# A change to a kernel

A Trainium2 kernel in raw Bass. Each change is traced through the code before it is run; then its result is given, and at the end why.

## The inputs

The reference program's inputs, by name, type and shape:

~~~text
x: float32 [3125, 64]
src: int32 [100000]
dst: int32 [100000]
edge_attr_32: float32 [100000, 32]
edge_attr_64: float32 [100000, 64]
L0_gnn_W1: float32 [5, 64, 128]
L0_gnn_b1: float32 [5, 128]
L0_gnn_W2: float32 [5, 128, 64]
L0_gnn_b2: float32 [5, 64]
L0_gnn_We1: float32 [5, 32, 64]
L0_gnn_be1: float32 [5, 64]
L0_gnn_We2: float32 [5, 64, 64]
L0_gnn_be2: float32 [5, 64]
L0_gnn_res_w: float32 [5]
L0_gnn_dot_scale: float32 [5]
L0_gnn_ln_g: float32 [5, 64]
L0_gnn_ln_b: float32 [5, 64]
L1_gnn_weight: float32 [64, 64]
L1_gnn_bias: float32 [64]
L2_gnn_l1_wq: float32 [64, 128]
L2_gnn_l1_bq: float32 [128]
L2_gnn_l1_wk: float32 [64, 128]
L2_gnn_l1_bk: float32 [128]
L2_gnn_l1_wv: float32 [64, 128]
L2_gnn_l1_bv: float32 [128]
L2_gnn_l1_ws: float32 [64, 64]
L2_gnn_l1_bs: float32 [64]
L2_gnn_l2_wq: float32 [64, 128]
L2_gnn_l2_bq: float32 [128]
L2_gnn_l2_wk: float32 [64, 128]
L2_gnn_l2_bk: float32 [128]
L2_gnn_l2_wv: float32 [64, 128]
L2_gnn_l2_bv: float32 [128]
L2_gnn_l2_ws: float32 [64, 64]
L2_gnn_l2_bs: float32 [64]
~~~

## The kernel

This version passes the check below. Parts that the changes do not touch are left out, as marked.

~~~python
from contextlib import ExitStack
import concourse.bass as bass
from concourse import mybir
ALU = mybir.AluOpType
ACT = mybir.ActivationFunctionType
F32 = mybir.dt.float32
BF16 = mybir.dt.bfloat16
I32 = mybir.dt.int32
# ... lines 9 to 14 stand in the diff
D = 64
E = 100000
DA = 32
LAYERS = 5
HEADS = 2
W = -(-N // P)
NP = W * P
TAIL = N - (W - 1) * P
EP = 125
ET = E // EP
GT = 8
QUAD = 4
TILES = -(-((E + W * W * (P - 1)) // P + W * (QUAD - 1)) // 32) * 32
NG = TILES // GT
U = 4
TRIPS = NG // U
IDS = D + LAYERS * D
ROW = IDS + 2
# ... lines 33 to 38 left out
JB = 4
IB = ET // JB
CC = 20
NCHUNK = IB // CC
CS = 8
SR = 4
QT = IB // CS
# ... lines 46 to 53 left out
G_LAG, S_LAG = 1, 5
RING = 4
PAIRS = NG + 8
# ... lines 57 to 59 left out
NQ = TILES // QUAD
# ... lines 61 to 64 left out
    def __init__(self, eng, sem, base=0):
        self.eng, self.sem, self.base, self.n = eng, sem, base, 0
# ... lines 67 to 70 left out
def graph_kernel(nc, x_in, src_in, dst_in, a32_in, a64_in, w1_in, b1_in, w2_in, b2_in, we1_in, be1_in,
                 we2_in, be2_in, resw_in, dots_in, lng_in, lnb_in, gw_in, gb_in, conv_in, out):
    with ExitStack() as ctx:
        def sb(name, shape, dt=F32):
            return ctx.enter_context(nc.sbuf_tensor(name, shape, dt))
        def sem(name):
            return ctx.enter_context(nc.semaphore(name))
        def dram(name, shape, dt=F32):
            return nc.dram_tensor(name, shape, dt, kind="Internal").ap()
# ... lines 80 to 86 stand in the diff
        iotap = sb("iotap", [P, 1])
        ident = sb("ident", [P, P])
# ... lines 89 to 92 left out
        offs = sb("offs", [1, TILES], I32)
        deg = sb("deg", [P, 2, W])
# ... lines 95 to 102 stand in the diff
        cols = sb("cols", [P, 4])
        scale = sb("scale", [P, 1])
# ... lines 105 to 107 left out
        BIG = 46976
        big = sb("big", [P, BIG])
        def carver(at=0):
            at = [at]
            def carve(*shape, dt=F32):
                n = 1
                for s in shape:
                    n *= s
                words = -(-n * {F32: 4, I32: 4, U32: 4, BF16: 2, U16: 2, U8: 1}[dt] // 4)
                v = big[:, at[0]:at[0] + words]
                at[0] += words
                assert at[0] <= BIG, (at[0], BIG)
                if dt != F32:
                    v = v.bitcast(dt)
                if len(shape) == 2:
                    v = v.rearrange("p (a b) -> p a b", a=shape[0])
                if len(shape) == 3:
                    v = v.rearrange("p (a b c) -> p a b c", a=shape[0], b=shape[1])
                return v
            carve.at = at
            return carve
        carve = carver()
# ... lines 130 to 134 left out
        after = carver(b_base)
# ... lines 136 to 144 left out
        kw = carve(ET)
# ... lines 146 to 169 stand in the diff
        pjv = carve(4)
        pj_i = carve(4, dt=I32)
        fj_i = carve(P, dt=I32)
# ... lines 173 to 179 stand in the diff
        cum = carve(2, W)
# ... lines 181 to 186 left out
        gio = carve(TILES)
# ... lines 188 to 194 stand in the diff
        cnt_base = b_base + 3 * ET + 2 * ET + 4 * ET
# ... lines 196 to 200 left out
        carve = carver(b_base)
        cmat = carve(W * W * P, dt=U16)
        rowst = carve(RING, GT, 2)
# ... lines 204 to 211 stand in the diff
        carve = carver()
# ... lines 213 to 216 left out
        xT = carve(NP)[0:D, :]
# ... lines 218 to 225 stand in the diff
        msg = carve(2, 512)
        res = carve(2, 512)
        parts = carve(RING, 3, 512, dt=BF16)
        hot = carve(RING, GT * P, dt=BF16)
# ... lines 230 to 232 left out
        carve = carver(c_base)
# ... lines 234 to 250 left out
        def bank(b, n=1):
            return ps[:, b * 512:(b + n) * 512]
# ... lines 253 to 256 left out
        pG = [pA, pB, pC, pD]
# ... lines 258 to 274 left out
        lhot_made = sem("lhot_made")
# ... lines 276 to 296 left out
        row_loaded = [sem(f"row_loaded{r}") for r in range(RING)]
        row_pooled = [sem(f"row_pooled{r}") for r in range(RING)]
        cmat_zeroed = sem("cmat_zeroed")
        ids_masked = sem("ids_masked")
        hots_ready = sem("hots_ready")
# ... lines 302 to 309 stand in the diff
        deg_ready = sem("deg_ready")
# ... lines 311 to 320 left out
        tab_hi = sem("tab_hi")
        tab_res = sem("tab_res")
# ... lines 323 to 329 stand in the diff
        m_ready = sem("m_ready")
        hi_ready = sem("hi_ready")
# ... lines 332 to 338 stand in the diff
        mask_done = sem("mask_done")
        mask_stored = sem("mask_stored")
        lnc_free = sem("lnc_free")
        scattered = sem("scattered")
# ... lines 343 to 372 left out
        PE, DVE, SP = mybir.EngineType.PE, mybir.EngineType.DVE, mybir.EngineType.SP
        POOL, SCALAR = mybir.EngineType.Pool, mybir.EngineType.Activation
        SP_SHARE, POOL_SHARE, ACT_SHARE = (0, 3), (3, 6), (6, 8)
        SOFT = 16 * (POOL_SHARE[1] - POOL_SHARE[0])
        HARD = 16 * GT - SOFT
        CLAMPED = "the table was clamped when it was made on the chip"
        def hold(eng):
            eng.nop(nofuse=True)
        def nodes(t):
            return t.rearrange("(w p) f -> p w f", p=P)
        def flat(t):
            return t.rearrange("p w f -> p (w f)")
# ... lines 385 to 388 left out
        def each(v, n):
            return v.unsqueeze(1).to_broadcast([v.shape[0], n, v.shape[1]])
# ... lines 391 to 394 left out
        class Step:
            def __init__(self, t, r):
                self.t, self.r = t, r
            def lag(self, k):
                return Step(self.t + (self.r - k) // U, (self.r - k) % U)
            @property
            def known(self):
                return isinstance(self.t, int)
            @property
            def i(self):
                return self.t * U + self.r
            def live(self, k=0):
                g = self.lag(k)
                return not g.known or 0 <= g.i < NG
        def steps(eng, body, aside=None):
# ... lines 410 to 418 left out
            for i in range(NG, NG + S_LAG):
                body(Step(i // U, i % U))
        def past(i, k):
# ... lines 422 to 448 stand in the diff
            sp.dma_start(dst_i[0:EP, :], dst_in.rearrange("(p t) -> p t", p=EP)).then_inc(ids_loaded, 16)
            a64_v = a64_in.rearrange("(p t) f -> p t f", p=EP)
            a32_v = a32_in.rearrange("(p t) f -> p t f", p=EP)
            def load_stage(t, j):
                tiles = bass.ds(j * IB + t * CS, CS)
                sp.dma_start(stage[0:EP, j, :, 0:D], a64_v[:, tiles, :]).then_inc(stage_loaded[j], 16)
                sp.dma_start(attr[0:EP, j, :, :], a32_v[:, tiles, :]).then_inc(attr_loaded[j], 16)
# ... lines 456 to 477 left out
            def load_keys(t, j):
                r = j % 2
                own = bass.ds(j * QT + t, 1)
# ... lines 481 to 509 left out
            for j in range(JB):
                sp.wait_ge(rows_sent[j], QT * 16 * CS)
            sp.wait_ge(tail_zeroed, 16)
            barrier(sp, "sorted")
            def store_unpacked(t, r):
                i = t * U + r
                sp.wait_ge(ohs_kept, i * 2 + 2)
                hold(sp)
                sp.dma_start(ohsD[bass.ds(i, 1)].rearrange("o p f -> (o p) f"), ohsT[:, r % 2, :]).then_inc(unpacked_stored[r % 2], 16)
                sp.wait_ge(hots_ready, i * 2 + 2)
# ... lines 520 to 533 stand in the diff
            cm = cmat.rearrange("p (w f) -> p w f", w=W)
            for a in range(0, W, 5):
                sp.dma_start(cntD[a:a + 5].rearrange("w p f -> p w f"), cm[:, a:a + 5, :]).then_inc(cmat_stored, 16)
            for k in range(2):
                sp.wait_ge(unpacked_stored[k], NG // 2 * 16)
            for r in range(RING):
                sp.wait_ge(dst_stored[r], TRIPS * 16)
# ... lines 541 to 543 left out
# ... lines 544 to 576 stand in the diff
                    v = v[bass.ds(l, 1)]
# ... lines 578 to 612 left out
        def _(pool):
# ... lines 614 to 620 left out
# ... lines 621 to 627 stand in the diff
            chain(pool.affine_select(out=ident[:, :], in_=ident[:, :], compare_op=ALU.not_equal, fill=1.0, base=0,
                                     pattern=[[-1, P]], channel_multiplier=1))
            pool.tensor_copy(identb[:, :], ident[:, :])
            pool.tensor_copy(iota1b[:, :], iota1[:, :])
            chain(pool.affine_select(out=tri, in_=tri, compare_op=ALU.is_gt, fill=0.0, base=0,
                                     pattern=[[-1, P]], channel_multiplier=1))
# ... lines 634 to 645 left out
            pool.memset(cmat.bitcast(F32)[:, half:], 0.0).then_inc(cmat_zeroed, 1)
            def mask_ids(t, r):
                i = t * U + r
                pool.wait_ge(row_loaded[r], t * HARD + HARD)
                pool.wait_ge(row_pooled[r], t * SOFT + SOFT)
                if past(i, 2):
                    pool.wait_ge(hots_ready, i * 2 - 2)
                    hold(pool)
                span = bass.ds(i * GT, GT)
# ... lines 655 to 691 stand in the diff
                    pool.dma_start(cload[k % RAW], cntD[bass.ds(l * MASKS + k, 1)].rearrange("o p f -> (o p) f")).then_inc(c_loaded, 16)
                def keep(k):
                    pool.dma_start(maskD[bass.ds(l * MASKS + k, 1)].rearrange("o p f -> (o p) f"), lnc[k % RAW]).then_inc(mask_stored, 16)
# ... lines 695 to 725 left out
        def _(act):
# ... lines 727 to 751 left out
            def stage_ids(t, j):
                tiles = bass.ds(j * IB + t * CS, CS)
# ... lines 754 to 782 left out
            def keep(t, r):
                i = t * U + r
                if past(i, 2):
# ... lines 786 to 806 stand in the diff
# ... lines 807 to 809 left out
            def root(nth):
                act.wait_ge(var_ready, nth)
                act.activation(st[:, 4, :], st[:, 3, :], ACT.Sqrt).then_inc(root_ready, 1)
            def copy_turned(first):
                for k, (a, b) in enumerate(CHUNKS):
                    act.wait_ge(n_turned, first + (k + 1))
# ... lines 816 to 824 stand in the diff
                    act.wait_ge(m_ready, base + g.i + 1)
                    if not g.known or g.i >= RING:
                        act.wait_ge(scattered, base + g.lag(RING).i + 1)
                    if positive:
                        act.activation(parts[:, g.r, 0, :], msg[:, g.r % 2, :], ACT.Relu).then_inc(hi_ready, 1)
                    else:
                        act.copy(parts[:, g.r, 0, :], msg[:, g.r % 2, :]).then_inc(hi_ready, 1)
            def middle(s, base):
                if s.live(3):
                    g = s.lag(3)
# ... lines 835 to 847 stand in the diff
# ... lines 848 to 913 left out
        def _(pe):
# ... lines 915 to 938 left out
            def turn_attr(t, j):
# ... lines 940 to 943 left out
                own = attr[0:EP, j, :, :].rearrange("p c f -> p (c f)")
# ... lines 945 to 947 left out
            def look_up(t, j):
                i = t * JB + j
                pe.wait_ge(lhot_made, i + 1)
# ... lines 951 to 958 stand in the diff
                n = P if p < 2 else D
                if past(at, 1):
                    pe.wait_ge(e_biased, at)
# ... lines 962 to 965 left out
            def edge_down(t, j, p):
                i = t * JB + j
                n = P if p < 2 else D
                for h in range(2 if p < 2 else 1):
# ... lines 970 to 972 left out
                    to = bank(4 + h)[0:EP, :]
# ... lines 974 to 976 left out
                    tiles = [(h, c) for c in range(4)] if p < 2 else [(k, c) for k in range(2) for c in range(4)]
# ... lines 978 to 1008 left out
            def count_group(t, r):
                i = t * U + r
                for h in range(2):
# ... lines 1012 to 1018 stand in the diff
                        last = pe.matmul(bank(4 + (r % 2) * 2 + h)[:, j * P:(j + 1) * P], ohD[:, r, m, :], ohS[:, r % 2, m, :], start=True, stop=True)
# ... lines 1020 to 1026 left out
            pe.wait_ge(ohs_kept, NG * 2)
            pe.matmul(bank(0)[:, 0:W], onesf, degin[:, :], start=True, stop=True).then_inc(total_made, 1)
            barrier(pe, "unpacked")
            def turn(src, first):
                for k, (a, b) in enumerate(CHUNKS):
                    if k >= 2:
                        pe.wait_ge(n_copied, first + (k - 1))
# ... lines 1034 to 1036 left out
                    last.then_inc(n_turned, 1)
# ... lines 1038 to 1061 stand in the diff
                                             start=False, stop=False, skip_group_check=True)
                    last.then_inc(scattered, 1)
            with pe.Fori(0, LAYERS) as l:
# ... lines 1065 to 1082 left out
                    last.then_inc(n_down, 1)
# ... lines 1084 to 1101 stand in the diff
            turn(t2, LAYERS * NCH)
# ... lines 1103 to 1173 left out
        def _(dve):
# ... lines 1175 to 1189 left out
            for s in range(NCHUNK):
                if s >= 2:
                    dve.wait_ge(counted, s - 1)
                for j in range(JB):
# ... lines 1194 to 1200 stand in the diff
            chain(dve.tensor_scalar(pj_i[:, 2:3], pj_i[:, 0:1], 31, None, ALU.bitwise_and))
# ... lines 1202 to 1236 left out
            dve.tensor_copy(tabT[:, 0, :], init)
# ... lines 1238 to 1243 stand in the diff
            bc(dve.scalar_tensor_tensor(be2v[0:3, :], be2h[0:3, :], step2[0:3, 0:1], be2r[0:3, :], ALU.mult, ALU.add))
# ... lines 1245 to 1250 left out
            def leaky(t, j, p):
                i = t * JB + j
                at = i * 3 + p
                n = P if p < 2 else D
                dve.wait_ge(e_biased, at + 1)
# ... lines 1256 to 1258 left out
                dve.scalar_tensor_tensor(hid[0:n, k, :, :], hb[0:n, k, :, :], 0.1, hb[0:n, k, :, :], ALU.mult, ALU.max).then_inc(e_act, 1)
            def find_slots(t, j):
                i = t * JB + j
                r = j % 2
                base = j * IB + t * CS
# ... lines 1264 to 1270 stand in the diff
                    last = dve.scalar_tensor_tensor(junk[0:EP, c * EP:(c + 1) * EP], keyb[0:EP, r, c * EP:(c + 1) * EP], key[0:EP, bass.ds(base + c, 1)],
                                                    tri[0:EP, 0:EP], ALU.is_equal, ALU.mult, accum_out=rank[0:EP, bass.ds(base + c, 1)])
                last.then_inc(ranked, 1)
                leaky(t, j, 0)
# ... lines 1275 to 1281 stand in the diff
                tiles = bass.ds(base, CS)
                dve.tensor_tensor(slotf[0:EP, tiles], rank[0:EP, tiles], first[0:EP, tiles], ALU.add).then_inc(slot_ready, 1)
# ... lines 1284 to 1312 left out
            dve.wait_ge(acc_summed, 1)
# ... lines 1314 to 1320 stand in the diff
            chain(dve.tensor_scalar(valid, tmpk, iotap[:, 0:1], None, ALU.is_gt))
# ... lines 1322 to 1327 left out
            kv_i, kw_i, kc_i = ki
            chain(dve.tensor_copy(kv_i, tmpk[0:1, :]))
# ... lines 1330 to 1345 stand in the diff
            dve.wait_ge(cmat_zeroed, 1)
            dve.memset(onesf, 1.0)
            def one_hots(t, r, m):
# ... lines 1349 to 1355 left out
                dve.tensor_scalar(ohS[:, r % 2, m, :], iota1b[:, :], idm[:, r % 2, m:m + 1], None, ALU.is_equal)
# ... lines 1357 to 1372 stand in the diff
                one_hots(0, 0, m)
            for r in range(U):
                count_tiles(0, r)
            with dve.Fori(1, TRIPS - 1) as t:
                for r in range(U):
# ... lines 1378 to 1388 stand in the diff
            chain(dve.tensor_reduce(total[:, 0:1], bank(0)[:, 0:W], AX_X, ALU.add))
# ... lines 1390 to 1400 left out
            def norm(ch, to, affine, nth):
# ... lines 1402 to 1406 left out
                dve.tensor_scalar(st[:, 3, :], st[:, 2, :], 1.0 / D, LN_EPS, ALU.mult, ALU.add).then_inc(var_ready, 1)
                dve.wait_ge(root_ready, nth)
                ch(dve.reciprocal(st[:, 5, :], st[:, 4, :]))
                ch(dve.tensor_tensor(to, t1, over(st[:, 5, :], D), ALU.mult))
                if affine:
                    ch(dve.tensor_tensor(to, to, each(rowb[:, 1, :], W), ALU.mult))
                    ch(dve.tensor_tensor(to, to, each(rowb[:, 2, :], W), ALU.add))
# ... lines 1414 to 1422 stand in the diff
                    dve.wait_ge(gathered, base + g.i + 1)
                    if not g.known or g.i >= 2:
                        dve.wait_ge(res_ready, base + g.lag(2).i + 1)
                    got = pG[g.r][:, :]
                    if kind == "edge":
                        dve.wait_ge(edge_loaded[g.r], (nth * TRIPS + g.t) * HARD + HARD)
                        dve.wait_ge(edge_pooled[g.r], (nth * TRIPS + g.t) * SOFT + SOFT)
                        dve.tensor_tensor(msg[:, g.r % 2, :], got, edge[:, g.r, :, :].rearrange("p c f -> p (c f)"), ALU.mult).then_inc(m_ready, 1)
# ... lines 1431 to 1455 left out
            with dve.Fori(0, LAYERS) as l:
                dve.wait_ge(weights, l * (16 * WEIGHT_DMAS) + 16 * WEIGHT_DMAS)
                def node_act(k):
# ... lines 1459 to 1462 left out
                    dve.scalar_tensor_tensor(hidn[:, k % 2, 0:n], hbn[:, k % 2, 0:n], 0.1, hbn[:, k % 2, 0:n], ALU.mult, ALU.max).then_inc(n_act, 1)
                node_act(0)
                for k, (a, b) in enumerate(CHUNKS):
# ... lines 1466 to 1468 left out
                    dve.tensor_tensor(tab[:, a:b, :], pAB[k % 2][:, 0:(b - a) * D].rearrange("p (w f) -> p w f", w=b - a),
# ... lines 1470 to 1475 stand in the diff
                def fix_counts(k, c):
# ... lines 1477 to 1496 left out
            norm(chain, x, False, LAYERS + 1)
# ... lines 1498 to 1503 stand in the diff
# ... lines 1504 to 1506 left out
            for k, (a, b) in enumerate(CHUNKS):
                dve.wait_ge(n_down, LAYERS * NCH + k + 1)
                dve.tensor_copy(flat(tab[:, a:b, :]), pAB[k % 2][:, 0:(b - a) * D]).then_inc(tab_ready, 1)
# ... lines 1510 to 1614 left out
~~~

## The check

Each version is built for the chip and then run in the instruction-level simulator with its race detector on. The run must end, and the outputs must be finite and agree with the reference within bounds. A version can fail by a data race, a semaphore race, a deadlock, NaN or inf, wrong values, a read of memory that it has not written, or a refusal by the build. The simulator fills memory that was never written with NaN and refuses most reads of bytes that still belong to an earlier tile.

## Change 1, to the kernel above

~~~diff
--- before.py
+++ after.py
@@ -9,6 +9,7 @@
 U32 = mybir.dt.uint32
 U16 = mybir.dt.uint16
 U8 = mybir.dt.uint8
+F8 = mybir.dt.float8e4
 AX_X = mybir.AxisListType.X
 P = 128
 N = 3125
@@ -80,7 +81,7 @@
         rows = dram("rows", (ROWS, ROW))
         keyT = dram("keyT", (ET, EP))
         blkT = dram("blkT", (ET, EP), BF16)
-        ohsD = dram("ohsD", (NG, P, GT * P), BF16)
+        ohsD = dram("ohsD", (NG, P, GT * P), U8)
         ohdD = dram("ohdD", (NG, P, GT * P), BF16)
         maskD = dram("maskD", (W, P, NP))
         cntD = dram("cntD", (W, P, NP), U16)
@@ -95,8 +96,9 @@
         degin = sb("degin", [P, W])
         excess = sb("excess", [P, 2])
         vq = sb("vq", [P, NQ])
-        pairs = sb("pairs", [1, PAIRS, GT], I32)
-        bucket = sb("bucket", [1, TILES], I32)
+        pairs = sb("pairs", [1, PAIRS, GT // 2], I32)
+        vtab = sb("vtab", [1, NQ], I32)
+        bucket = sb("bucket", [1, TILES // 2], I32)
         st = sb("st", [P, 8, W])
         w1 = sb("w1", [D, 2 * D])
         w2 = sb("w2", [2 * D, D])
@@ -146,24 +148,28 @@
         key = carve(ET)
         blk = carve(ET)
         cnt = carve(IB, W)
-        tabT = carve(IB + 1, W)
         shared = carve.at[0]
         ohv = [carve(JB * CC, 32, dt=BF16) for _ in range(2)]
         ohw = [carve(JB * CC, W + 1, dt=BF16) for _ in range(2)]
         carve = carver(shared)
         keyb = carve(2, CS * EP)
         blkb = carve(2, CS * EP, dt=BF16)
-        lhot = carve(2, CS * EP)
+        lhot = carve(2, CS * EP + 4, dt=BF16)
+        tabh = carve(IB + 1, 2, W, dt=BF16)
         keyS = carve(len(KEYS), EP)
         blkS = carve(len(KEYS), EP + 1, dt=BF16)
         stage = carve(SR, CS, ROW)
         attr = carve(SR, CS, DA)
         sidx = carve(SR, CS, dt=U32)
+        late = carve.at[0]
         slotf = carve(ET)
         rank = carve(ET)
         first = carve(ET)
         junk = carve(TILES)
-        junk2 = carve(CS, W)
+        junk2 = carve(CS, 2 * W)
+        tmpk = carve(TILES)
+        assert carve.at[0] - late >= (IB + 1) * W
+        tabT = big[:, late:late + (IB + 1) * W].rearrange("p (i w) -> p i w", w=W)
         tri = carve(P)
         ones = carve(P)
         fjv = carve(2, P)
@@ -173,7 +179,7 @@
         sumj = carve(P)
         prej = carve(P)
         vtri = carve(P)
-        wid = carve(W)
+        wid = carve(2 * W)
         csum = carve(W)
         nn = carve(2, W)
         nn_i = carve(W, dt=I32)
@@ -188,7 +194,6 @@
         flat_cnt = cnt.rearrange("p i w -> p (i w)")
         acc3 = [flat_cnt[:, k * TILES:(k + 1) * TILES] for k in range(3)]
         acc4 = junk
-        tmpk = carve(TILES)
         oft = big[:, b_base:b_base + TILES]
         ki = [big[0:1, shared + k * TILES:shared + (k + 1) * TILES].bitcast(I32) for k in range(3)]
         assert 3 * TILES <= 5 * CS * EP
@@ -204,8 +209,9 @@
         idm = carve(2, 2 * GT)
         ohS = carve(2, GT, P, dt=BF16)
         ohD = carve(RING, GT, P, dt=BF16)
-        ohsT = carve(2, GT * P, dt=BF16)
+        ohsT = carve(2, GT * P, dt=U8)
         dq = carve(NQ)
+        dqr = carve(2 * U)
         dqj = carve(NQ)
         onesf = carve(P)
         total = carve(W)
@@ -218,8 +224,10 @@
         c_base = carve.at[0]
         tab = carve(W, D)
         tres = carve(W, D)
-        tabp = [carve(W, D, dt=BF16) for _ in range(3)]
-        ohsR = carve(RING, GT * P, dt=BF16)
+        tabq = carve(W, 3 * D, dt=BF16)
+        tabp = [tabq[:, :, c * D:(c + 1) * D] for c in range(3)]
+        slices = carve(RING, 2, 3 * D, dt=BF16)
+        ohsR = carve(RING, GT * P, dt=U8)
         edge = carve(RING, GT, D)
         hbn = carve(2, 512)
         hidn = carve(2, 512)
@@ -302,8 +310,9 @@
         half_done = sem("half_done")
         dst_stored = [sem(f"dst_stored{r}") for r in range(RING)]
         ohs_kept = sem("ohs_kept")
+        dq_kept = sem("dq_kept")
         unpacked_stored = [sem(f"unpacked_stored{r}") for r in range(2)]
-        c_added = sem("c_added")
+        c_added = [sem(f"c_added{m}") for m in range(GT)]
         total_made = sem("total_made")
         cmat_ready = sem("cmat_ready")
         cmat_stored = sem("cmat_stored")
@@ -323,7 +332,8 @@
         tab_mid = sem("tab_mid")
         tab_lo = sem("tab_lo")
         l_chain = sem("l_chain")
-        ohs_loaded = [sem(f"ohs_loaded{r}") for r in range(RING)]
+        ohs_loaded = [sem(f"ohs_loaded{r}") for r in range(RING // 2)]
+        sliced = sem("sliced")
         edge_loaded = [sem(f"edge_loaded{r}") for r in range(RING)]
         edge_pooled = [sem(f"edge_pooled{r}") for r in range(RING)]
         gathered = sem("gathered")
@@ -332,7 +342,7 @@
         res_ready = sem("res_ready")
         mid_ready = sem("mid_ready")
         lo_ready = sem("lo_ready")
-        hot_loaded = [sem(f"hot_loaded{r}") for r in range(RING)]
+        hot_loaded = [sem(f"hot_loaded{r}") for r in range(RING // 2)]
         c_loaded = sem("c_loaded")
         ln_made = sem("ln_made")
         fix_chain = sem("fix_chain")
@@ -422,27 +432,35 @@
             return not isinstance(i, int) or i >= k
         def chunk(t, j, k):
             return t + (j + k) // JB, (j + k) % JB
-        def load_edges(eng, engine, s, lo, hi, col, landed):
+        def starts(engine, t, lo, hi):
+            n = (hi - lo) * U
             _, v = nc.values_load_multi_w_load_instructions(
-                offs[0:1, bass.ds(s.i * GT + lo, hi - lo)], engines=(engine,), min_val=0, max_val=E, skip_runtime_bounds_check_because=CLAMPED)
+                offs[0:1, bass.ds(t * n + lo * NG, n)], engines=(engine,), min_val=0, max_val=E, skip_runtime_bounds_check_because=CLAMPED)
+            return v
+        def load_edges(eng, v, s, lo, hi, col, landed):
             for j in range(lo, hi):
-                eng.dma_start(edge[:, s.r, j, :], rows[bass.ds(v[j - lo], P), col]).then_inc(landed[s.r], 16)
-        def load_ids(eng, engine, i, r, lo, hi, landed):
-            _, v = nc.values_load_multi_w_load_instructions(
-                offs[0:1, bass.ds(i * GT + lo, hi - lo)], engines=(engine,), min_val=0, max_val=E, skip_runtime_bounds_check_because=CLAMPED)
+                eng.dma_start(edge[:, s.r, j, :], rows[bass.ds(v[s.r * (hi - lo) + j - lo], P), col]).then_inc(landed[s.r], 16)
+        def load_ids(eng, v, r, lo, hi, landed):
             for j in range(lo, hi):
-                eng.dma_start(rowst[:, r, j, :], rows[bass.ds(v[j - lo], P), IDS:ROW]).then_inc(landed[r], 16)
+                eng.dma_start(rowst[:, r, j, :], rows[bass.ds(v[r * (hi - lo) + j - lo], P), IDS:ROW]).then_inc(landed[r], 16)
+        def halves(v, top):
+            return [y.with_bounds(min_val=0, max_val=top) for x in v for y in (x & 0xFFFF, x >> 16)]
         def blocks(engine, at):
             _, v = nc.values_load_multi_w_load_instructions(
-                pairs[0:1, :, :].rearrange("o a b -> o (a b)")[0:1, bass.ds(at * GT, GT)], engines=(engine,),
+                pairs[0:1, :, :].rearrange("o a b -> o (a b)")[0:1, bass.ds(at * (GT // 2), GT)], engines=(engine,),
                 min_val=0, max_val=((W - 1) * D << 16) + (W - 1) * D, skip_runtime_bounds_check_because=CLAMPED)
-            return ([(x & 0xFFFF).with_bounds(min_val=0, max_val=(W - 1) * D) for x in v],
-                    [(x >> 16).with_bounds(min_val=0, max_val=(W - 1) * D) for x in v])
+            w = halves(v, (W - 1) * D)
+            return w[:GT], w[GT:]
+        def tables_of(engine, t):
+            _, v = nc.values_load_multi_w_load_instructions(
+                vtab[0:1, bass.ds(t * (2 * U), 2 * U)], engines=(engine,), min_val=0, max_val=(W - 1) * 3 * D,
+                skip_runtime_bounds_check_because=CLAMPED)
+            return v
         def bucket_of(engine, at):
             _, v = nc.values_load_multi_w_load_instructions(
-                bucket[0:1, bass.ds(at * GT, GT)], engines=(engine,), min_val=0,
-                max_val=((W - 1) << 26) + ((W - 1) << 20) + W * W - 1, skip_runtime_bounds_check_because=CLAMPED)
-            return v
+                bucket[0:1, bass.ds(at * (GT // 2), GT)], engines=(engine,), min_val=0,
+                max_val=((W * W - 1) << 16) + W * W - 1, skip_runtime_bounds_check_because=CLAMPED)
+            return halves(v, W * W - 1)
         @block.sync
         def _(sp):
             sp.dma_start(src_i[0:EP, :], src_in.rearrange("(p t) -> p t", p=EP)).then_inc(ids_loaded, 16)
@@ -520,14 +538,16 @@
                 hold(sp)
                 sp.dma_start(ohdD[bass.ds(i, 1)].rearrange("o p f -> (o p) f"),
                              ohD[:, r, :, :].rearrange("p a b -> p (a b)")).then_inc(dst_stored[r], 16)
+            v = starts(SP, 0, *SP_SHARE)
             for r in range(RING):
-                load_ids(sp, SP, r, r, *SP_SHARE, row_loaded)
+                load_ids(sp, v, r, *SP_SHARE, row_loaded)
             with sp.Fori(0, TRIPS - 1) as t:
+                v = starts(SP, t + 1, *SP_SHARE)
                 for r in range(U):
-                    store_unpacked(t, r)
                     sp.wait_ge(ids_masked, t * U + (r + 1))
                     hold(sp)
-                    load_ids(sp, SP, t * U + (r + U), r, *SP_SHARE, row_loaded)
+                    load_ids(sp, v, r, *SP_SHARE, row_loaded)
+                    store_unpacked(t, r)
             for r in range(U):
                 store_unpacked(TRIPS - 1, r)
             sp.wait_ge(cmat_ready, 1)
@@ -544,33 +564,38 @@
             sp.wait_ge(const_ready, 2)
             sp.dma_start(x[0:TAIL, W - 1, :], x_in[(W - 1) * P:N, :]).then_inc(x_loaded, 16)
             def load_group(s):
-                sp.dma_start(ohsR[:, s.r, :], ohsD[bass.ds(s.i, 1)].rearrange("o p f -> (o p) f")).then_inc(ohs_loaded[s.r], 16)
+                sp.dma_start(ohsR[:, s.r:s.r + 2, :], ohsD[bass.ds(s.i, 2)].rearrange("g p f -> p g f")).then_inc(ohs_loaded[s.r // 2], 16)
             def load_hot(s, base):
                 if not s.known or s.i >= RING:
-                    sp.wait_ge(scattered, base + s.lag(RING).i + 1)
+                    sp.wait_ge(scattered, base + s.lag(RING).i + 2)
                     hold(sp)
-                sp.dma_start(hot[:, s.r, :], ohdD[bass.ds(s.i, 1)].rearrange("o p f -> (o p) f")).then_inc(hot_loaded[s.r], 16)
+                sp.dma_start(hot[:, s.r:s.r + 2, :], ohdD[bass.ds(s.i, 2)].rearrange("g p f -> p g f")).then_inc(hot_loaded[s.r // 2], 16)
             def load_pass(base, col):
-                def step(s):
-                    if not s.known or s.i >= RING:
-                        sp.wait_ge(gathered, base + s.lag(RING).i + 1)
+                v = []
+                def step(s, lag):
+                    if col is not None and s.r == 0:
                         hold(sp)
-                    load_group(s)
+                        v[:] = starts(SP, s.t, *SP_SHARE)
+                    if s.r % 2 == 0:
+                        if not s.known or s.i >= RING:
+                            sp.wait_ge(gathered, base + s.lag(RING).i + 2)
+                            hold(sp)
+                        load_group(s)
+                        if lag is not None:
+                            load_hot(s.lag(lag), base)
                     if col is not None:
                         if not s.known or s.i >= RING:
                             sp.wait_ge(m_ready, base + s.lag(RING).i + 1)
                             hold(sp)
-                        load_edges(sp, SP, s, *SP_SHARE, col, edge_loaded)
+                        load_edges(sp, v, s, *SP_SHARE, col, edge_loaded)
                 for i in range(RING):
-                    step(Step(0, i))
-                    load_hot(Step(0, i), base)
+                    step(Step(0, i), 0)
                 for i in range(RING):
-                    step(Step(1, i))
+                    step(Step(1, i), None)
                 with sp.Fori(2, TRIPS) as t:
                     for r in range(U):
-                        step(Step(t, r))
-                        load_hot(Step(t, r).lag(RING), base)
-                for r in range(U):
+                        step(Step(t, r), RING)
+                for r in range(0, U, 2):
                     load_hot(Step(TRIPS - 1, r), base)
             with sp.Fori(0, LAYERS) as l:
                 def layer(v):
@@ -621,7 +646,7 @@
             pool.iota(iota1[:, :], pattern=[[1, P]], base=1, channel_multiplier=0, allow_small_or_imprecise_dtypes=True)
             pool.iota(iotap[:, :], pattern=[[0, 1]], base=0, channel_multiplier=1, allow_small_or_imprecise_dtypes=True)
             pool.iota(pj_i[:, 0:1], pattern=[[0, 1]], base=0, channel_multiplier=1)
-            pool.iota(wid, pattern=[[1, W]], base=0, channel_multiplier=0, allow_small_or_imprecise_dtypes=True)
+            pool.iota(wid, pattern=[[0, 2], [1, W]], base=0, channel_multiplier=0, allow_small_or_imprecise_dtypes=True)
             pool.iota(gio, pattern=[[1, TILES]], base=0, channel_multiplier=0, allow_small_or_imprecise_dtypes=True)
             pool.iota(fjv[:, 0, :], pattern=[[1, JB], [0, 32]], base=0, channel_multiplier=0, allow_small_or_imprecise_dtypes=True)
             pool.iota(fjv[:, 1, :], pattern=[[0, JB], [1, 32]], base=0, channel_multiplier=0, allow_small_or_imprecise_dtypes=True)
@@ -655,37 +680,42 @@
                 for k in range(2):
                     last = pool.tensor_tensor(idm[:, r % 2, k * GT:(k + 1) * GT], rowst[:, r, :, k], valid[:, span], ALU.mult)
                 last.then_inc(ids_masked, 1)
-            def more_ids(t, r):
+            def more_ids(t, r, v):
                 pool.wait_ge(ids_masked, t * U + (r + 1))
                 hold(pool)
-                load_ids(pool, POOL, t * U + (r + U), r, *POOL_SHARE, row_pooled)
+                load_ids(pool, v, r, *POOL_SHARE, row_pooled)
+            v = starts(POOL, 0, *POOL_SHARE)
             for r in range(RING):
-                load_ids(pool, POOL, r, r, *POOL_SHARE, row_pooled)
+                load_ids(pool, v, r, *POOL_SHARE, row_pooled)
+            v = starts(POOL, 1, *POOL_SHARE)
             for r in range(U):
                 mask_ids(0, r)
-                more_ids(0, r)
+                more_ids(0, r, v)
             with pool.Fori(1, TRIPS - 1) as t:
+                v = starts(POOL, t + 1, *POOL_SHARE)
                 for r in range(U):
                     mask_ids(t, r)
-                    more_ids(t, r)
+                    more_ids(t, r, v)
             for r in range(U):
                 mask_ids(TRIPS - 1, r)
             barrier(pool, "unpacked")
             pool.memset(x[:, W - 1, :], 0.0)
             pool.drain().then_inc(const_ready, 1)
             def edges(base, col, a, b):
-                def one(s):
+                def one(s, v):
                     if not s.known or s.i >= RING:
                         pool.wait_ge(m_ready, base + s.lag(RING).i + 1)
                         hold(pool)
-                    load_edges(pool, POOL, s, *POOL_SHARE, col, edge_pooled)
+                    load_edges(pool, v, s, *POOL_SHARE, col, edge_pooled)
                 if a == 0:
+                    v = starts(POOL, 0, *POOL_SHARE)
                     for r in range(U):
-                        one(Step(0, r))
+                        one(Step(0, r), v)
                     a = 1
                 with pool.Fori(a, b) as t:
+                    v = starts(POOL, t, *POOL_SHARE)
                     for r in range(U):
-                        one(Step(t, r))
+                        one(Step(t, r), v)
             pool.drain().then_inc(lnc_free, RAW)
             with pool.Fori(0, LAYERS) as l:
                 def counts(k):
@@ -786,21 +816,28 @@
                     act.wait_ge(unpacked_stored[r % 2], t * 32 + 16 * (r // 2))
                 for h in range(2):
                     act.wait_ge(half_done, i * 2 + (h + 1))
-                    act.activation(ohsT[:, r % 2, h * 512:(h + 1) * 512], bank((r % 2) * 2 + h), ACT.Copy,
-                                   accum_out=dq[:, bass.ds(i * 2 + h, 1)]).then_inc(ohs_kept, 1)
-            def more_ids(t, r):
+                    act.activation(ohsT[:, r % 2, h * 512:(h + 1) * 512].bitcast(F8), bank((r % 2) * 2 + h), ACT.Copy, saturate=False,
+                                   accum_out=dqr[:, r * 2 + h:r * 2 + h + 1]).then_inc(ohs_kept, 1)
+                if r == U - 1:
+                    act.wait_ge(ohs_kept, i * 2 + 2)
+                    act.copy(dq[:, bass.ds(t * (2 * U), 2 * U)], dqr).then_inc(dq_kept, 1)
+                    act.wait_ge(dq_kept, t + 1)
+            def more_ids(t, r, v):
                 act.wait_ge(ids_masked, t * U + (r + 1))
                 hold(act)
-                load_ids(act, SCALAR, t * U + (r + U), r, *ACT_SHARE, row_loaded)
+                load_ids(act, v, r, *ACT_SHARE, row_loaded)
+            v = starts(SCALAR, 0, *ACT_SHARE)
             for r in range(RING):
-                load_ids(act, SCALAR, r, r, *ACT_SHARE, row_loaded)
+                load_ids(act, v, r, *ACT_SHARE, row_loaded)
+            v = starts(SCALAR, 1, *ACT_SHARE)
             for r in range(U):
+                more_ids(0, r, v)
                 keep(0, r)
-                more_ids(0, r)
             with act.Fori(1, TRIPS - 1) as t:
+                v = starts(SCALAR, t + 1, *ACT_SHARE)
                 for r in range(U):
+                    more_ids(t, r, v)
                     keep(t, r)
-                    more_ids(t, r)
             for r in range(U):
                 keep(TRIPS - 1, r)
             act.wait_ge(deg_ready, 2)
@@ -816,9 +853,9 @@
                     act.copy(xT[:, a * P:b * P], pT[k % 2][0:D, 0:(b - a) * P]).then_inc(n_copied, 1)
             def table_parts(nth, all_ready):
                 act.wait_ge(tab_ready, all_ready)
-                act.copy(flat(tabp[0]), flat(tab)).then_inc(tab_hi, 1)
+                act.copy(tabp[0], tab).then_inc(tab_hi, 1)
                 act.wait_ge(tab_res, nth + 1)
-                act.copy(flat(tabp[1]), flat(tres)).then_inc(tab_mid, 1)
+                act.copy(tabp[1], tres).then_inc(tab_mid, 1)
             def upper(s, base, positive):
                 if s.lag(2).live():
                     g = s.lag(2)
@@ -835,13 +872,17 @@
                     act.wait_ge(res_ready, base + g.i + 1)
                     act.copy(parts[:, g.r, 1, :], res[:, g.r % 2, :]).then_inc(mid_ready, 1)
             def edge_pass(base, positive, col, aside=None):
+                v = list(starts(SCALAR, 0, *ACT_SHARE))
                 for r in range(U):
-                    load_edges(act, SCALAR, Step(0, r), *ACT_SHARE, col, edge_loaded)
+                    load_edges(act, v, Step(0, r), *ACT_SHARE, col, edge_loaded)
                 def body(s):
+                    if s.r == 0 and (not s.known or RING <= s.i < NG):
+                        hold(act)
+                        v[:] = starts(SCALAR, s.t, *ACT_SHARE)
                     upper(s, base, positive)
                     if not s.known or RING <= s.i < NG:
                         hold(act)
-                        load_edges(act, SCALAR, s, *ACT_SHARE, col, edge_loaded)
+                        load_edges(act, v, s, *ACT_SHARE, col, edge_loaded)
                     middle(s, base)
                 steps(act, body, aside)
             with act.Fori(0, LAYERS) as l:
@@ -951,8 +992,8 @@
                 if past(i, 1):
                     pe.wait_ge(slot_ready, i)
                 for c in range(CS):
-                    last = pe.matmul(bank(6)[0:EP, c * W:(c + 1) * W], lhot[:, j % 2, c * EP:(c + 1) * EP],
-                                     tabT.rearrange("p i w -> p (i w)")[:, bass.ds(t * (CS * W) + c * W, W)], start=True, stop=True)
+                    last = pe.matmul(bank(6)[:, c * 2 * W:(c + 1) * 2 * W], lhot[:, j % 2, c * EP:c * EP + P],
+                                     tabh.rearrange("p i k w -> p (i k w)")[:, bass.ds(t * (CS * 2 * W) + c * 2 * W, 2 * W)], start=True, stop=True)
                 last.then_inc(looked, 1)
             def edge_up(t, j, p):
                 at = (t * JB + j) * 3 + p
@@ -1012,7 +1053,7 @@
                     pe.wait_ge(hots_ready, i * 2 + (h + 1))
                     if past(i, 2):
                         pe.wait_ge(ohs_kept, i * 2 + (h - 3))
-                        pe.wait_ge(c_added, i * GT + (4 * h - 12))
+                        pe.wait_ge(c_added[4 * h + 3], i - 1)
                     for j in range(4):
                         m = 4 * h + j
                         pe.matmul(bank((r % 2) * 2 + h)[:, j * P:(j + 1) * P], ohS[:, r % 2, m, :], identb[:, :], start=True, stop=True)
@@ -1038,24 +1079,25 @@
             def open_sums():
                 for b in range(4):
                     pe.matmul(bank(b), zerob[:, :], zerob[:, 0:1].to_broadcast([P, 512]), start=True, stop=False, skip_group_check=True)
-            def gather(s, v, base, nth):
+            def gather(s, base, nth):
                 if s.live(G_LAG):
                     g = s.lag(G_LAG)
-                    pe.wait_ge(ohs_loaded[g.r], (nth * TRIPS + g.t) * 16 + 16)
+                    pe.wait_ge(ohs_loaded[g.r // 2], (nth * TRIPS + g.t) * 16 + 16)
+                    pe.wait_ge(sliced, base + g.i + 1)
                     if not g.known or g.i >= RING:
                         pe.wait_ge(m_ready, base + g.lag(RING).i + 1)
+                    hold(pe)
                     for q in range(0, GT, QUAD):
-                        part = [flat(tabp[c])[:, bass.ds(v[q], D)] for c in range(3)]
                         for j in range(q, q + QUAD):
                             for c in range(3):
-                                last = pe.matmul(pG[g.r][:, j * D:(j + 1) * D], ohsR[:, g.r, j * P:(j + 1) * P],
-                                                 part[c], start=(c == 0), stop=(c == 2))
+                                last = pe.matmul(pG[g.r][:, j * D:(j + 1) * D], ohsR[:, g.r, j * P:(j + 1) * P].bitcast(F8),
+                                                 slices[:, g.r, q // QUAD, c * D:(c + 1) * D], start=(c == 0), stop=(c == 2))
                     last.then_inc(gathered, 1)
             def scatter(s, w, base, nth):
                 if s.live(S_LAG):
                     g = s.lag(S_LAG)
                     pe.wait_ge(lo_ready, base + g.i + 1)
-                    pe.wait_ge(hot_loaded[g.r], (nth * TRIPS + g.t) * 16 + 16)
+                    pe.wait_ge(hot_loaded[g.r // 2], (nth * TRIPS + g.t) * 16 + 16)
                     for j in range(GT):
                         for c in range(3):
                             last = pe.matmul(pacc[:, bass.ds(w[j], D)], hot[:, g.r, j * P:(j + 1) * P], parts[:, g.r, c, j * D:(j + 1) * D],
@@ -1084,18 +1126,22 @@
                 open_sums()
                 pe.wait_ge(tab_lo, l + 1)
                 hold(pe)
+                two = []
                 def body(s):
-                    v, w = blocks(PE, s.i)
-                    scatter(s, w, l * NG, l)
-                    gather(s, v, l * NG, l)
+                    if s.r % 2 == 0:
+                        two[:] = blocks(PE, s.i)
+                    scatter(s, two[s.r % 2], l * NG, l)
+                    gather(s, l * NG, l)
                 steps(pe, body)
                 pe.drain().then_inc(summed, 1)
             barrier(pe, "L0")
             def plain_pass(base, nth):
+                two = []
                 def body(s):
-                    v, w = blocks(PE, s.i)
-                    scatter(s, w, base, nth)
-                    gather(s, v, base, nth)
+                    if s.r % 2 == 0:
+                        two[:] = blocks(PE, s.i)
+                    scatter(s, two[s.r % 2], base, nth)
+                    gather(s, base, nth)
                 steps(pe, body)
                 pe.drain().then_inc(summed, 1)
             pe.wait_ge(x_ready, LAYERS + 2)
@@ -1194,7 +1240,7 @@
                     cut = slice(s * CC, (s + 1) * CC)
                     dve.tensor_tensor(ohv[s % 2][0:EP, j * CC:(j + 1) * CC, :], each(fjv[0:EP, 1, 0:32], CC),
                                       over(kv_v[0:EP, j, cut], 32), ALU.is_equal)
-                    last = dve.tensor_tensor(ohw[s % 2][0:EP, j * CC:(j + 1) * CC, 0:W], each(wid[0:EP, :], CC),
+                    last = dve.tensor_tensor(ohw[s % 2][0:EP, j * CC:(j + 1) * CC, 0:W], each(wid[0:EP, 0:W], CC),
                                              over(kw_v[0:EP, j, cut], W), ALU.is_equal)
                 last.then_inc(hots_made, 1)
             chain(dve.tensor_scalar(pj_i[:, 1:2], pj_i[:, 0:1], 5, None, ALU.logical_shift_right))
@@ -1238,6 +1284,9 @@
             for w in range(W):
                 last = dve.tensor_tensor_scan(tabT[:, 1:IB + 1, w], cnt[:, :, w], zrow[:, 0:IB], init[:, w:w + 1], ALU.add, ALU.add)
             chain(last)
+            chain(dve.tensor_copy(tabh[:, :, 0, :], tabT))
+            chain(dve.tensor_tensor(tabh[:, :, 1, :], tabT, tabh[:, :, 0, :], ALU.subtract))
+            chain(dve.memset(lhot[:, :, CS * EP:], 0.0))
             dve.wait_ge(edge_weights, 16 * EDGE_DMAS)
             bc = Chain(dve, be2_chain)
             bc(dve.tensor_copy(be2h[0:3, :], be2r[0:3, :]))
@@ -1264,7 +1313,7 @@
                 dve.wait_ge(key_loaded[r], t * 64 + (j // 2 * 32 + 32))
                 if past(i, 2):
                     dve.wait_ge(looked, i - 1)
-                dve.tensor_scalar(lhot[:, r, :], blkb[:, r, :], iotap[:, 0:1], None, ALU.is_equal).then_inc(lhot_made, 1)
+                dve.tensor_scalar(lhot[:, r, 0:CS * EP], blkb[:, r, :], iotap[:, 0:1], None, ALU.is_equal).then_inc(lhot_made, 1)
                 if past(i, 1):
                     dve.wait_ge(slot_chain, i)
                 for c in range(CS):
@@ -1275,7 +1324,7 @@
                 dve.wait_ge(looked, i + 1)
                 for c in range(CS):
                     last = dve.scalar_tensor_tensor(junk2[0:EP, c, :], wid[0:EP, :], kw[0:EP, bass.ds(base + c, 1)],
-                                                    bank(6)[0:EP, c * W:(c + 1) * W], ALU.is_equal, ALU.mult, accum_out=first[0:EP, bass.ds(base + c, 1)])
+                                                    bank(6)[0:EP, c * 2 * W:(c + 1) * 2 * W], ALU.is_equal, ALU.mult, accum_out=first[0:EP, bass.ds(base + c, 1)])
                 last.then_inc(slot_chain, 1)
                 leaky(t, j, 1)
                 dve.wait_ge(slot_chain, i + 1)
@@ -1314,7 +1363,10 @@
             chain(dve.tensor_tensor(oft, tmpk, sums0, ALU.subtract))
             dve.drain().then_inc(acc_read, 1)
             chain(dve.tensor_scalar(oft, oft, float(E), None, ALU.min))
-            chain(dve.tensor_copy(offs[0:1, :], oft[0:1, :]))
+            tiles = oft[0:1, :].rearrange("o (g k) -> o g k", k=GT)
+            for lo, hi in (SP_SHARE, POOL_SHARE, ACT_SHARE):
+                last = dve.tensor_copy(offs[0:1, lo * NG:hi * NG].rearrange("o (g k) -> o g k", k=hi - lo), tiles[:, :, lo:hi])
+            chain(last)
             dve.wait_ge(acc_summed, 2)
             chain(dve.tensor_tensor(tmpk, sums3, oft, ALU.subtract))
             dve.drain().then_inc(acc_read, 1)
@@ -1330,16 +1382,15 @@
             chain(dve.tensor_copy(kw_i, oft[0:1, :]))
             chain(dve.scalar_tensor_tensor(tmpk[0:1, :], oft[0:1, :], float(W), tmpk[0:1, :], ALU.mult, ALU.add))
             chain(dve.tensor_copy(kc_i, tmpk[0:1, :]))
-            chain(dve.tensor_scalar(bucket[0:1, :], kv_i, 20, None, ALU.logical_shift_left))
-            chain(dve.tensor_tensor(kc_i, kc_i, bucket[0:1, :], ALU.bitwise_or))
-            chain(dve.tensor_scalar(bucket[0:1, :], kw_i, 26, None, ALU.logical_shift_left))
-            chain(dve.tensor_tensor(bucket[0:1, :], kc_i, bucket[0:1, :], ALU.bitwise_or))
-            flat_pairs = pairs[0:1, :, :].rearrange("o a b -> o (a b)")
+            chain(dve.tensor_scalar(vtab[0:1, :], kv_i.rearrange("o (q k) -> o q k", k=QUAD)[:, :, 0], 3 * D, None, ALU.mult))
+            def two_in_one(to, of, shift):
+                of = of.rearrange("o (a b) -> o a b", b=2)
+                chain(dve.tensor_scalar(to, of[:, :, 0], shift, None, ALU.logical_shift_left))
+                chain(dve.tensor_scalar(of[:, :, 1], of[:, :, 1], shift + 16, None, ALU.logical_shift_left))
+                chain(dve.tensor_tensor(to, to, of[:, :, 1], ALU.bitwise_or))
+            two_in_one(bucket[0:1, :], kc_i, 0)
             chain(dve.memset(pairs[0:1, :, :], 0))
-            chain(dve.tensor_scalar(flat_pairs[:, G_LAG * GT:G_LAG * GT + TILES], kv_i, 6, None, ALU.logical_shift_left))
-            chain(dve.tensor_scalar(kw_i, kw_i, 22, None, ALU.logical_shift_left))
-            late = flat_pairs[:, S_LAG * GT:S_LAG * GT + TILES]
-            chain(dve.tensor_tensor(late, late, kw_i, ALU.bitwise_or))
+            two_in_one(pairs[0:1, S_LAG:S_LAG + NG, :].rearrange("o a b -> o (a b)"), kw_i, 6)
             barrier(dve, "sorted")
             half = W * W * P // 4
             dve.memset(cmat.bitcast(F32)[:, 0:half], 0.0)
@@ -1357,16 +1408,19 @@
                 last = dve.tensor_scalar(ohD[:, r, m, :], iota1b[:, :], idm[:, r % 2, GT + m:GT + m + 1], None, ALU.is_equal)
                 if m % 4 == 3:
                     last.then_inc(hots_ready, 1)
+            two = []
             def count_tiles(t, r):
                 i = t * U + r
-                at = [(x & 0xFFFFF).with_bounds(min_val=0, max_val=W * W - 1) for x in bucket_of(DVE, i)]
+                if r % 2 == 0:
+                    hold(dve)
+                    two[:] = bucket_of(DVE, i)
                 for m in range(GT):
                     if m % 4 == 0:
                         dve.wait_ge(half_done, i * 2 + (m // 4 + 1))
-                    own = cmat[:, bass.ds(at[m] * P, P)]
+                    own = cmat[:, bass.ds(two[r % 2 * GT + m] * P, P)]
                     if past(i, 1) or m:
-                        dve.wait_ge(c_added, i * GT + m)
-                    dve.tensor_tensor(own, own, bank(4 + (r % 2) * 2 + m // 4)[:, (m % 4) * P:(m % 4 + 1) * P], ALU.add).then_inc(c_added, 1)
+                        dve.wait_ge(c_added[(m - 1) % GT], i + (1 if m else 0))
+                    dve.tensor_tensor(own, own, bank(4 + (r % 2) * 2 + m // 4)[:, (m % 4) * P:(m % 4 + 1) * P], ALU.add).then_inc(c_added[m], 1)
                     if not past(i, NG - 1) or not isinstance(i, int):
                         one_hots(*chunk(t, r, 1), m)
             for m in range(GT):
@@ -1378,11 +1432,12 @@
                     count_tiles(t, r)
             for r in range(U):
                 count_tiles(TRIPS - 1, r)
-            dve.wait_ge(c_added, NG * GT)
+            for m in range(GT):
+                dve.wait_ge(c_added[m], NG)
             dve.drain().then_inc(cmat_ready, 1)
             chain(dve.tensor_reduce(degin[:, :], cmat.rearrange("p (w f) -> p w f", w=W), AX_X, ALU.add))
             dve.drain().then_inc(deg_ready, 1)
-            dve.wait_ge(ohs_kept, NG * 2)
+            dve.wait_ge(dq_kept, TRIPS)
             for v in range(W):
                 chain(dve.scalar_tensor_tensor(dqj, vq[:, :], float(v), dq, ALU.is_equal, ALU.mult, accum_out=deg[:, 0, v:v + 1]))
             dve.wait_ge(total_made, 1)
@@ -1414,9 +1469,21 @@
             sums = pacc[:, 0:W * D]
             def table_parts(nth):
                 dve.wait_ge(tab_hi, nth + 1)
-                dve.tensor_tensor(flat(tres), flat(tab), flat(tabp[0]), ALU.subtract).then_inc(tab_res, 1)
+                dve.tensor_tensor(tres, tab, tabp[0], ALU.subtract).then_inc(tab_res, 1)
                 dve.wait_ge(tab_mid, nth + 1)
-                dve.tensor_tensor(flat(tabp[2]), flat(tres), flat(tabp[1]), ALU.subtract).then_inc(tab_lo, 1)
+                dve.tensor_tensor(tabp[2], tres, tabp[1], ALU.subtract).then_inc(tab_lo, 1)
+            names = []
+            def slice_tables(s, base):
+                if s.live(0):
+                    if s.r == 0:
+                        hold(dve)
+                        names[:] = tables_of(DVE, s.t)
+                    if not s.known or s.i >= RING:
+                        dve.wait_ge(gathered, base + s.lag(RING).i + 1)
+                        hold(dve)
+                    for q in range(2):
+                        last = dve.tensor_copy(slices[:, s.r, q, :], flat(tabq)[:, bass.ds(names[s.r * 2 + q], 3 * D)])
+                    last.then_inc(sliced, 1)
             def message(s, base, kind, nth):
                 if s.live(2):
                     g = s.lag(2)
@@ -1470,6 +1537,7 @@
                                       each(rowb[:, 0, :], b - a), ALU.add).then_inc(tab_ready, 1)
                 table_parts(l)
                 def body(s):
+                    slice_tables(s, l * NG)
                     message(s, l * NG, "edge", l)
                     rest(s, l * NG, "edge")
                     lower(s, l * NG)
@@ -1498,6 +1566,7 @@
             barrier(dve, "L0")
             def plain_pass(base, kind):
                 def body(s):
+                    slice_tables(s, base)
                     message(s, base, kind, LAYERS)
                     rest(s, base, kind)
                     lower(s, base)
~~~

### Trace

Step 1. The hunks in order.
- Constants and DRAM: `F8`; `ohsD` becomes U8.
- SBUF: `pairs` and `bucket` at half width, new `vtab`.
- Carving: `tabT` moves over `slotf`..`tmpk`; `lhot` bf16 with 4 pad columns; new `tabh`; `junk2` and `wid` doubled; `tmpk` moved; `ohsT` U8; new `dqr`, `tabq`, `slices`; `ohsR` U8.
- Semaphores: `dq_kept`, `sliced`, `c_added[8]`; `ohs_loaded` and `hot_loaded` become two each.
- Helpers: `starts`, `halves`, `blocks`, `tables_of`, `bucket_of`.
- SP: id loads before stores, groups loaded in pairs.
- Pool and ACT: registers loaded per trip; ACT writes fp8 and gathers sums in `dqr`.
- PE: bf16 lookup in bank 6, gather from `slices`, blocks read every second step.
- DVE: `tabh`, repacked tables, per-m `c_added`, `slice_tables` in both passes.

Step 2. Sizes. TILES = 1504, NG = 188, TRIPS = 47, NQ = 376, W = 25, ET = 800, IB = 200. `tabT` needs 201*25 = 5025 words; slotf+rank+first+junk+junk2+tmpk = 2400+1504+400+1504 = 5808, so the assert holds. `ohv`/`ohw` take 2560+2080 = 4640 words from `shared`. `keyb`+`blkb`+`lhot` end at 4004, so they overlay part of `tabh`. `tabh` is filled after `cnt`, which is itself made from those products, and the copies are chained. `ki` takes 4512 words there, after the last lookup. No clash shows.

Step 3. Is the two-part table exact? Values stay below 2^17. A bf16 head leaves a residual of at most 256, an integer that bf16 holds. One accumulating instruction adds both halves against `wid` = 0..24 twice. Bank 6 holds 8*50 = 400 fp32 words, under 512. The last stationary slice is 875..1003 of 1004 columns, and `dve.memset(lhot[:, :, CS * EP:], 0.0)` is chained before the first `lhot_made`. Finite and exact.

Step 4. Offsets. `offs[lo*NG + g*(hi-lo) + k]` is written; `starts` reads from `t*n + lo*NG` with n = (hi-lo)*4 and indexes `r*(hi-lo)+j-lo`. For SP, t=1, r=2: 12+6 = 18 = group 6 times 3. It agrees. Trip 46 ends at 564 = 3*188.

Step 5. Packed words. `pairs` at step s reads 8 words from 4s, so groups s-5 and s-4 serve steps s and s+1. The last read is at 192, and 194 rows is within 196. The high half is at most 1536<<16, which stays positive. `bucket` has 624<<16 at most, and index `r % 2 * GT + m` picks the right half. `vtab` is 192*v, at most 4608, and `tabq` has 25*192 = 4800 columns. All in range.

Step 6. Unpack order. ACT now runs `more_ids(i)` before `keep(i)`, and so waits on `ids_masked` i+1. Pool needs `hots_ready` 2i-2, hence DVE's count of group i-3 and PE's group i-3, which needs `ohs_kept` only for group i-5. ACT has passed that. SP's new order needs the same masks. No cycle.

Step 7. `dqr`: four groups fill 8 columns. `act.wait_ge(ohs_kept, i * 2 + 2)` precedes the copy, and `act.wait_ge(dq_kept, t + 1)` precedes the next overwrite. 47*8 = 376 columns are filled, and DVE waits for `dq_kept` 47. Closed by those two waits on the engine's own increments.

Step 8. `c_added`: at i=0, m=1 DVE waits `c_added[0]`>=1; at i=1, m=0 it waits `c_added[7]`>=1. PE at i=2, h=0 waits `c_added[3]`>=1, so group 0 has read bank 4. The middle and end run alike, with 188 for each m.

Step 9. Paired loads. SP at even i waits for `gathered` i-2, so groups through i-3 are gathered and the slots of i-4 and i-3 are free. It then loads hot i-4, i-3 once `scattered` is i-6. PE's step i-2 scatters i-7 and gathers i-3, and what it needs was loaded at SP step i-4 or earlier. Trip 0's hot comes in the prologue, trip 1's at t=2, trip 46's after the loop. Each pair semaphore receives 16 per trip, and PE waits on `(nth*TRIPS+g.t)*16+16`. No deadlock or mixed increment.

Step 10. Fp8 stationary of 0 and 1 against bf16 moving: the values are exact. The Trainium skill does not say that the mix of dtypes is refused.

Step 11. `slices`: who writes what the copy reads? `slice_tables` reads `flat(tabq)[:, bass.ds(names[...], 3 * D)]`, all three parts of a block. `tabp[0]` is ACT's, covered by `dve.wait_ge(tab_hi, nth + 1)`. `tabp[1]` is ACT's, covered by `dve.wait_ge(tab_mid, nth + 1)`. `tabp[2]` is DVE's own: `dve.tensor_tensor(tabp[2], tres, tabp[1], ALU.subtract).then_inc(tab_lo, 1)`. Its only printed waiter is PE's `pe.wait_ge(tab_lo, l + 1)`.

Step 12. Does anything else order that write before the first copy? After `table_parts(l)` DVE enters `body`. At step 0, `slice_tables` issues `hold(dve)`, a register load, no `gathered` wait (s.i < RING), then the `tensor_copy`. `hold` is a nop, a sequencer instruction, which by the Trainium skill's PSUM page waits only for dispatch of earlier work, not for completion. The Vector engine page (VectorE: DVE Perf Modes) says that the drain after an op does not make a same-engine read-after-write safe: without a semaphore the tail of a tile just written was read stale. Other such spots in this kernel carry a wait (`chain`, `c_added`, `dq_kept`). Here the 1600-element subtract and the following copy overlap in bytes `2*D:3*D` of each block. The register load reads `vtab` and orders nothing about `tabq`.

Step 13. Could omitted lines hold the wait? Lines 1477 to 1496 hold the call of `steps` and are not printed; a wait on `tab_lo` by DVE there had no purpose before this change, since DVE did not read `tabp[2]`. The plain passes have the same form.

Step 14. Slot reuse of `slices`: from group 4 on, `dve.wait_ge(gathered, base + s.lag(RING).i + 1)` frees the slot, and PE waits for `sliced`. Across layers DVE's use of the sums follows PE's drain. That side is ordered.

Step 15. Weighing. Layout, packing, counts and lags all agree. What stays open is the DVE write of `tabp[2]` against the DVE read by `slice_tables`, once PE's wait on `tab_lo` no longer covers the real reader. It would be met in layer 0's first step, on every schedule, before any output is compared. The forecast is a report by the race detector of a read after an unordered write in `tabq`. The residual doubt is the unprinted lines around the `steps` call.

Verdict before the run: it fails with a data race (chance of passing: 20 in 100).

### Result

The version failed with a data race.

~~~text
RaceCondition: Single-core race (core 0)
READ(big) without proper synchronization with prior op WRITE(big) which is DVE instruction #6899, but this READ is only synchronized with DVE instructions through #6898.
Prior Instruction I-26066 : DVE TensorTensor wait:S[tab_mid]>=R[DVE_tmp_26061] out=[dt.bfloat16@big_set+25728:[[93952, 128], [192, 25], [1, 64]]] in=[dt.float32@big_set+11200:[[46976, 128], [1, 1600]], dt.bfloat16@big_set+25664:[[93952, 128], [192, 25], [1, 64]]] op=AluOpType.subtract  update:S[tab_lo]++1
Current Instruction I-26085 : DVE TensorCopy out=[dt.bfloat16@big_set+30400:[[93952, 128], [1, 192]]] in=[dt.bfloat16@big_set:R[DVE_tmp_26090][[93952, 128], [1, 192]]] 
~~~

## Trying a fix

Steps 11 and 12 found this fault. I-26066, DVE #6899, writes `tabp[2]` at 25728; I-26085, the first `slices` copy, reads `tabq` through a register while synchronized only through #6898. A repair can make DVE wait for `tab_lo`; inside `table_parts` it serves every caller.

~~~diff
--- before.py
+++ after.py
@@ -1473,4 +1473,5 @@
                 dve.wait_ge(tab_mid, nth + 1)
                 dve.tensor_tensor(tabp[2], tres, tabp[1], ALU.subtract).then_inc(tab_lo, 1)
+                dve.wait_ge(tab_lo, nth + 1)
             names = []
             def slice_tables(s, base):
~~~

The subtract raises `tab_lo` once per `table_parts` call, so `nth + 1` is its own count, as with `tab_hi` and `tab_mid`. DVE then starts no copy before the subtract has completed, and no deadlock arises because the wait needs only earlier DVE work. Plain passes likely call `table_parts` through left-out lines. The remaining risk is a second fault later in the passes, such as fp8 values or slot reuse, which this stop hid. Chance of passing: 85 in 100.

The patched version passed the check.

The run confirms that DVE's wait on `tab_lo` ends the report and that no second fault was hidden behind it in the check; the patched version was not run on a chip. The patch cures the fault. Ahead of the first copy, in the printed lines it holds back only DVE's `hold` and first register load until the subtract has completed. The same wait could stand before the first copy. That the plain passes call `table_parts` remains a guess at left-out lines.

## Why change 1 failed

The rule comes from the message: program order on DVE does not synchronise a read with an earlier DVE write. Before the change PE read `tabp[2]`, and `pe.wait_ge(tab_lo, l + 1)` covered it.

Chip harm is unclear. The Vector engine page's measured copy case is stale in the writer's last ≈32 bf16 columns, and one intervening DVE op removes it. Which block the first copy reads is a runtime value.

The trace in hindsight. The forecast was right, and steps 11 and 12 decided it. Both hold, except that `2*D:3*D` in step 12 counts bf16 elements, not bytes. Step 13 rested on left-out lines and inferred that DVE had no `tab_lo` wait there; the result settles that for the reported pass. The register operand in the `tab_mid` wait fits the layer loop, so layer 0's first step is likely. The failing run did not reach the plain passes. Step 10's doubt about fp8 against bf16 is settled as far as the build and simulator go, since the patched version passed.

To carry over. When a change moves a read from one engine to the engine that writes the data, look for a wait or an explicit drain that puts the write's completion before the first read, such as a wait on the write's own semaphore, or on one that another engine raises after it has waited for that write. The old reader's wait alone does not protect it, and a nop or register load on the queue does not either.
